# Hybrid layer: state-space mixer, top-1 expert feed-forward, attention, second feed-forward

A Trainium2 kernel in raw Bass, and a series of changes to it. Each change is traced through the code, then its result is given.

Each stage gives each engine that it uses its own program inside one `nc.Block()`, and counting semaphores order the engines against each other. `ffn_stage` normalises eight tiles of 128 tokens, routes each token to its top expert, scatters the rows to `slots_x`, and runs 23 tiles (8 shared, 15 routed) as a software pipeline over `ORDER`. In a pipeline step the tensor engine does gate-up for tile `s`, `down` for tile `s - 2`, and transposes for the neighbouring tiles, while the scalar and vector engines apply Silu, form the product and empty PSUM. `gu`, `pd`, `sg`, `h`, `xg`, `xgT` and `yout` alternate by parity, and the steps in `LOOP` are traced in pairs under `Fori`. `attention_stage` works through 24 score blocks per batch in numbered slots and near its end computes the statistics that the second feed-forward normalises with.

## The inputs

The reference program's inputs, by name, type and shape:

~~~text
L0_attn_a_hidden_states: float32 [4, 256, 256]
L0_attn_a_in_proj_w: float32 [1344, 256]
L0_attn_a_conv_w: float32 [768, 4]
L0_attn_a_conv_b: float32 [768]
L0_attn_a_dt_bias: float32 [64]
L0_attn_a_A_log: float32 [64]
L0_attn_a_D: float32 [64]
L0_attn_a_norm_w: float32 [512]
L0_attn_a_out_proj_w: float32 [256, 512]
L0_attn_b_wq: float32 [256, 256]
L0_attn_b_wk: float32 [64, 256]
L0_attn_b_wv: float32 [64, 256]
L0_attn_b_wo: float32 [256, 256]
L0_ffn_router_w: float32 [8, 256]
L0_ffn_gate_up_proj: float32 [8, 256, 1024]
L0_ffn_down_proj: float32 [8, 512, 256]
L0_ffn_shared_gate_w: float32 [256, 512]
L0_ffn_shared_up_w: float32 [256, 512]
L0_ffn_shared_down_w: float32 [512, 256]
~~~

## The kernel

This version passes the check below. Parts that the changes do not touch are left out, as marked.

~~~python
from contextlib import ExitStack
import concourse.bass as bass
from concourse import mybir
from concourse.alu_op_type import AluOpType as ALU
F32 = mybir.dt.float32
BF16 = mybir.dt.bfloat16
I32 = mybir.dt.int32
U32 = mybir.dt.uint32
ACT = mybir.ActivationFunctionType
AX = mybir.AxisListType
P = 128
B, L, D = 4, 256, 256
TOK = B * L
NT = TOK // P
KD = D // P
EPS = 1e-5
E, FI = 8, 512
KF = FI // P
SHARED = E
NR = NT + E - 1
NJ = NT + NR
class Steps:
    def __init__(self):
        self.n = 0
    def step(self):
        self.n += 1
        return 1
def ffn_stage(nc, x, W, tag, load_behind=None, out=None):
    with ExitStack() as ctx:
        def sb(name, shape, dt=F32):
            return ctx.enter_context(nc.sbuf_tensor(tag + name, shape, dt))
        def ps(name, shape, dt=F32):
            return ctx.enter_context(nc.psum_tensor(tag + name, shape, dt))
        def sem(name):
            return ctx.enter_context(nc.semaphore(tag + name))
        C = W["consts"]
# ... lines 37 to 78 left out
        logitT_ready = sem("logitT_ready")
        logit_in_psum = sem("logit_in_psum")
        top_ready = sem("top_ready")
        score_ready = sem("score_ready")
        onehot_ready = sem("onehot_ready")
        ranks_in_psum = sem("ranks_in_psum")
        route_ready = sem("route_ready")
        scattered = sem("scattered")
        gathered = [sem(f"gathered{t}") for t in range(NT)]
        xg_loaded = [sem(f"xg_loaded{i}") for i in range(2)]
        xgT_in_psum = sem("xgT_in_psum")
        xgT_ready = sem("xgT_ready")
        gu_ready = sem("gu_ready")
# ... lines 92 to 98 left out
        stored = sem("stored")
        y_stored = [sem(f"y_stored{i}") for i in range(2)]
        slots_x = W["slots_x"]
        slots_y = W["slots_y"]
        block = ctx.enter_context(nc.Block())
        LOOP = range(NT + 4, NJ - 1)
        ORDER = ([("shared", t) for t in range(5)] + [("routed", r) for r in range(12)] + [("shared", 5)]
                 + [("routed", r) for r in range(12, NR)] + [("shared", t) for t in range(6, NT)])
        STEP_OF = {tile: j for j, tile in enumerate(ORDER)}
        LOOP = range(10, 16)
        def routed(s):
            return ORDER[s][1] if 0 <= s < NJ and ORDER[s][0] == "routed" else None
        def steps(eng, step):
            for j in range(0, LOOP.start):
                step(j, j)
            with eng.Fori(0, len(LOOP) // 2) as i:
                for u in range(2):
                    step(2 * i + (LOOP.start + u), LOOP.start + u)
            for j in range(LOOP.stop, NJ + 2):
                step(j, j)
        @block.sync
        def _(sp):
            def load(r):
                sp.dma_start(xg[r % 2][:, :], slots_x[r * P:(r + 1) * P, :]).then_inc(xg_loaded[r % 2], 16)
            if load_behind:
                load_behind(sp)
            sp.wait_ge(scattered, 16 * NT)
            for r in range(2):
                load(r)
            for r in range(NR + 3):
                if r + 2 < NR:
                    sp.wait_ge(xgT_in_psum, r + 1)
                    load(r + 2)
                if r >= 3:
                    q = r - 3
                    sp.wait_ge(y_taken, STEP_OF["routed", q] + 1)
                    sp.dma_start(slots_y[q * P:(q + 1) * P, :], yout[q % 2][:, :]).then_inc(y_stored[q % 2], 16)
            if out is not None:
                for t in range(NT):
                    sp.wait_ge(x_ready, t + 1)
                    sp.dma_start(out[:, t, :], x[:, t, :]).then_inc(stored, 16)
                sp.wait_ge(stored, 16 * NT)
        @block.gpsimd
        def _(pool):
            pool.wait_ge(var_ready, 1)
            pool.tensor_tensor(rstd[:, :], vareps[:, :], C["minus_half"], ALU.pow).then_inc(rstd_ready, 1)
            for t in range(NT):
                pool.wait_ge(route_ready, 2 + t)
                pool.indirect_dma_start(out=slots_x, out_offset=bass.IndirectOffsetOnAxis(ap=slot[:, t:t + 1], axis=0),
                                        in_=xscaled[:, t, :], in_offset=None).then_inc(scattered, 16)
            pool.wait_ge(y_stored[0], 16 * ((NR + 1) // 2))
            pool.wait_ge(y_stored[1], 16 * (NR // 2))
            for t in range(NT):
                pool.indirect_dma_start(out=yback[:, t, :], out_offset=None, in_=slots_y,
                                        in_offset=bass.IndirectOffsetOnAxis(ap=slot[:, t:t + 1], axis=0)).then_inc(gathered[t], 16)
        @block.vector
        def _(dve):
            own = Steps()
            dve.tensor_scalar(vareps[:, :], meanvar[:, :, 1], EPS, None, ALU.add).then_inc(var_ready, 1)
            dve.wait_ge(rstd_ready, 1)
            for t in range(NT):
                dve.tensor_scalar(xn[:, t, :], x[:, t, :], meanvar[:, t, 0:1], rstd[:, t:t + 1],
                                  ALU.subtract, ALU.mult).then_inc(xn_ready, 1)
            dve.wait_ge(logitT_in_psum, 1)
            dve.tensor_copy(logitT[:, :], gu[1][0:E, :]).then_inc(logitT_ready, 1)
            dve.wait_ge(logit_in_psum, 1)
            dve.tensor_copy(logit[:, :, :], px[:, 0:NT * E].rearrange("p (t e) -> p t e", e=E)).then_inc(dve_done, own.step())
            dve.wait_ge(dve_done, own.n)
            dve.tensor_reduce(top[:, :], logit[:, :, :], AX.X, ALU.max).then_inc(top_ready, 1)
            dve.wait_ge(top_ready, 1)
            t3 = tmp[:, :].rearrange("p (t e) -> p t e", e=E)
            dve.tensor_tensor(onehot[:, :, :], logit[:, :, :], top[:, :].unsqueeze(2).broadcast_to([P, NT, E]), ALU.is_ge).then_inc(dve_done, own.step())
            dve.wait_ge(dve_done, own.n)
            dve.tensor_tensor(t3, onehot[:, :, :], C["weigh"], ALU.mult).then_inc(dve_done, own.step())
            dve.wait_ge(dve_done, own.n)
            dve.tensor_reduce(first[:, :], t3, AX.X, ALU.max).then_inc(dve_done, own.step())
            dve.wait_ge(dve_done, own.n)
            dve.tensor_tensor(onehot[:, :, :], t3, first[:, :].unsqueeze(2).broadcast_to([P, NT, E]), ALU.is_equal).then_inc(onehot_ready, 1)
            dve.wait_ge(onehot_ready, 1)
            dve.wait_ge(ranks_in_psum, 1)
            pr = pd[0]
            dve.tensor_copy(rank[:, :, :], pr[:, 0:NT * E].rearrange("p (t e) -> p t e", e=E)).then_inc(dve_done, own.step())
            dve.tensor_copy(counts[:, :, :], pr[:, NT * E:2 * NT * E].rearrange("p (t e) -> p t e", e=E)).then_inc(dve_done, own.step())
            dve.memset(before[:, 0, :], 0.0).then_inc(dve_done, own.step())
            for t in range(NT):
                dve.wait_ge(dve_done, own.n)
                dve.tensor_tensor(before[:, t + 1, :], before[:, t, :], counts[:, t, :], ALU.add).then_inc(dve_done, own.step())
            dve.wait_ge(dve_done, own.n)
            dve.tensor_tensor(t3, before[:, NT, :].unsqueeze(2).broadcast_to([P, E, NT]), C["steps"], ALU.is_gt).then_inc(dve_done, own.step())
            dve.wait_ge(dve_done, own.n)
            dve.tensor_reduce(tiles_of[:, :], t3, AX.X, ALU.add).then_inc(dve_done, own.step())
            dve.wait_ge(dve_done, own.n)
            dve.tensor_tensor(t3, tiles_of[:, :].unsqueeze(1).broadcast_to([P, E, E]), C["upto"], ALU.mult).then_inc(dve_done, own.step())
            dve.wait_ge(dve_done, own.n)
            dve.tensor_reduce(tile_end[:, :], t3, AX.X, ALU.add).then_inc(dve_done, own.step())
            dve.wait_ge(dve_done, own.n)
            dve.tensor_tensor(base[:, :], tile_end[:, :], tiles_of[:, :], ALU.subtract).then_inc(dve_done, own.step())
            dve.tensor_tensor(rank[:, :, :], rank[:, :, :], before[:, 0:NT, :], ALU.add).then_inc(dve_done, own.step())
            dve.tensor_tensor(cmp[:, :, :], tile_end[0:1, :].unsqueeze(1).broadcast_to([1, NR, E]), C["tile_no"], ALU.is_le).then_inc(dve_done, own.step())
            dve.wait_ge(dve_done, own.n)
            dve.scalar_tensor_tensor(t3, base[:, :].unsqueeze(1).broadcast_to([P, NT, E]), float(P), rank[:, :, :], ALU.mult, ALU.add).then_inc(dve_done, own.step())
            dve.tensor_reduce(expf[:, :], cmp[:, :, :], AX.X, ALU.add).then_inc(dve_done, own.step())
            dve.wait_ge(dve_done, own.n)
            dve.tensor_tensor(rank[:, :, :], t3, onehot[:, :, :], ALU.mult).then_inc(dve_done, own.step())
            dve.tensor_copy(expert[:, :], expf[:, :]).then_inc(dve_done, own.step())
            dve.wait_ge(dve_done, own.n)
            dve.tensor_reduce(slotf[:, :], rank[:, :, :], AX.X, ALU.add).then_inc(dve_done, own.step())
            dve.wait_ge(dve_done, own.n)
            dve.tensor_copy(slot[:, :], slotf[:, :]).then_inc(route_ready, 1)
            dve.wait_ge(score_ready, 1)
            for t in range(NT):
                dve.tensor_scalar(xscaled[:, t, :], xn[:, t, :], score[:, t:t + 1], None, ALU.mult).then_inc(route_ready, 1)
            def step(j, s):
                u = s % 2
                r1 = routed(s + 1)
                if r1 is not None:
                    dve.wait_ge(xgT_in_psum, j + (r1 + 1 - s))
                    dve.wait_ge(gu_ready, j)
                    dve.tensor_copy(xgT[r1 % 2][:, :, :], px[:, 0:D].rearrange("p (k n) -> p k n", k=KD)).then_inc(xgT_ready, 1)
                if s < NJ:
                    dve.wait_ge(silu_ready, j + 1)
                    if s >= 2:
                        dve.wait_ge(hT_in_psum, j - 1)
                    dve.tensor_tensor(h[u][:, :], sg[u][:, :], gu[u][:, FI:], ALU.mult).then_inc(h_ready, 1)
                if s >= 2:
                    dve.wait_ge(y_in_psum, j - 1)
                    r = routed(s - 2)
                    if r is None:
                        t = ORDER[s - 2][1]
                        dve.tensor_tensor(x[:, t, :], x[:, t, :], pd[u][:, 0:D], ALU.add).then_inc(y_taken, 1)
                    else:
                        if r >= 2:
                            dve.wait_ge(y_stored[r % 2], 8 * (j + (r - s - r % 2)))
                        dve.tensor_copy(yout[r % 2][:, :], pd[u][:, 0:D]).then_inc(y_taken, 1)
            steps(dve, step)
            dve.wait_ge(y_taken, NJ)
            for t in range(NT):
                dve.wait_ge(gathered[t], 16)
                dve.tensor_tensor(x[:, t, :], x[:, t, :], yback[:, t, :], ALU.add).then_inc(x_ready, 1)
        @block.scalar
        def _(act):
            for g in range(NT // 2):
                act.wait_ge(xnT_in_psum, g + 1)
                act.activation(xnT[:, :, 2 * g * P:2 * (g + 1) * P], gu[0][:, (g % 2) * 512:(g % 2) * 512 + 512].rearrange("p (k n) -> p k n", k=KD),
                               ACT.Copy).then_inc(xnT_ready, 1)
            act.wait_ge(top_ready, 1)
            act.activation(score[:, :], top[:, :], ACT.Sigmoid).then_inc(score_ready, 1)
            def step(j, s):
                u = s % 2
                if s < NJ:
                    act.wait_ge(gu_ready, j + 1)
                    if s >= 2:
                        act.wait_ge(h_ready, j - 1)
                    act.activation(sg[u][:, :], gu[u][:, 0:FI], ACT.Silu).then_inc(silu_ready, 1)
                if 1 <= s <= NJ:
                    act.wait_ge(hT_in_psum, j)
                    if s >= 3:
                        act.wait_ge(y_in_psum, j - 2)
                    act.activation(hT[(u + 1) % 2][:, :, :], pt[:, :].rearrange("p (k n) -> p k n", k=KF), ACT.Copy).then_inc(hT_ready, 1)
            steps(act, step)
        @block.tensor
        def _(pe):
# ... lines 261 to 276 left out
            def logits_to_tokens():
                pe.wait_ge(logitT_ready, 1)
                for t in range(NT):
                    mm = pe.transpose(px[:, t * E:(t + 1) * E], logitT[:, t * P:(t + 1) * P], ident[0:E, 0:E])
                mm.then_inc(logit_in_psum, 1)
            def ranks():
                pe.wait_ge(onehot_ready, 1)
                oh = onehot[:, :, :].rearrange("p t e -> p (t e)")
                pe.matmul(pd[0][:, 0:NT * E], C["below"], oh, start=True, stop=True)
                pe.matmul(pd[0][:, NT * E:2 * NT * E], C["ones"], oh, start=True, stop=True).then_inc(ranks_in_psum, 1)
            def gate_up(u, lhsT, e):
                for half in range(2):
                    cols = slice(half * FI, (half + 1) * FI)
                    for k in range(KD):
                        rhs = W["gate_up"][:, bass.ds(e, 1), k, cols].rearrange("p a n -> p (a n)")
                        mm = pe.matmul(gu[u][:, cols], lhsT(k), rhs, start=(k == 0), stop=(k == KD - 1))
                mm.then_inc(gu_ready, 1)
            def down(u, e):
                for k in range(KF):
                    rhs = W["down"][:, bass.ds(e, 1), k, :].rearrange("p a n -> p (a n)")
                    mm = pe.matmul(pd[u][:, 0:D], hT[u][:, k, :], rhs, start=(k == 0), stop=(k == KF - 1))
                mm.then_inc(y_in_psum, 1)
            def with_expert(r, may_be_unused, work, bank, done):
                e = pe.value_load(expert[0:1, bass.ds(r, 1)], min_val=0, max_val=E)
                if not may_be_unused:
                    work(e)
                    return
                with pe.If(e < E):
                    work(e)
                with pe.If(e > E - 1):
                    pe.matmul(bank[:, 0:E], ident, ident[:, 0:E], start=True, stop=True).then_inc(done, 1)
            def step(j, s):
                u = s % 2
                if s < NJ:
                    r = routed(s)
                    if s >= 2:
                        pe.wait_ge(h_ready, j - 1)
                    if r is None:
                        t = ORDER[s][1]
                        gate_up(u, lambda k: xnT[:, k, t * P:(t + 1) * P], SHARED)
                    else:
                        pe.wait_ge(xgT_ready, j + (r + 1 - s))
                        if r == 0:
                            pe.wait_ge(W["late_loads"][1], 32)
                        may_be_unused = r >= NT or s in LOOP and routed(LOOP.stop - 1) >= NT
                        with_expert(j + (r - s), may_be_unused, lambda e: gate_up(u, lambda k: xgT[r % 2][:, k, :], e), gu[u], gu_ready)
                if s == 0:
                    logits_to_tokens()
                if s == 1:
                    ranks()
                if s >= 2:
                    r = routed(s - 2)
                    pe.wait_ge(hT_ready, j - 1)
                    if s == 2:
                        pe.wait_ge(W["late_loads"][0], 16)
                    if s >= 4:
                        pe.wait_ge(y_taken, j - 3)
                    if r is None:
                        down(u, SHARED)
                    else:
                        may_be_unused = r >= NT or s in LOOP and routed(LOOP.stop - 3) >= NT
                        with_expert(j + (r - s), may_be_unused, lambda e: down(u, e), pd[u], y_in_psum)
                if 1 <= s <= NJ:
                    pe.wait_ge(h_ready, j)
                    for k in range(KF):
                        mm = pe.transpose(pt[:, k * P:(k + 1) * P], h[(u + 1) % 2][:, k * P:(k + 1) * P], ident)
                    mm.then_inc(hT_in_psum, 1)
                r1 = routed(s + 1)
                if r1 is not None:
                    pe.wait_ge(xg_loaded[r1 % 2], 8 * (j + (r1 + 2 - s - r1 % 2)))
                    if r1 >= 1:
                        pe.wait_ge(xgT_ready, j + (r1 - s))
                    for k in range(KD):
                        mm = pe.transpose(px[:, k * P:(k + 1) * P], xg[r1 % 2][:, k * P:(k + 1) * P], ident)
                    mm.then_inc(xgT_in_psum, 1)
            steps(pe, step)
H, HKV, HD = 32, 8, 8
G, HALF, REP = HKV // 2, 2, H // HKV
TS = L // P
ROWS = 64
TYPES = 6
QKV = (H + 2 * HKV) * HD
QK = (H + HKV) * HD
def attention_stage(nc, x, W, tag):
    with ExitStack() as ctx:
        def sb(name, shape, dt=F32):
            return ctx.enter_context(nc.sbuf_tensor(tag + name, shape, dt))
        def ps(name, shape, dt=F32):
            return ctx.enter_context(nc.psum_tensor(tag + name, shape, dt))
        def sem(name):
            return ctx.enter_context(nc.semaphore(tag + name))
        C = W["consts"]
        SB, FB, LAG = 3, 3, 2
        stats = sb("stats", [P, TS, 6])
        meanvar = sb("meanvar", [P, TS, 2])
        rstd = sb("rstd", [P, TS])
        vareps = sb("vareps", [P, TS])
        xn = sb("xn", [P, TS, D])
        xnT = sb("xnT", [P, KD, L])
        ropeA = sb("ropeA", [P, QK])
        ropeB = sb("ropeB", [P, QK])
# ... lines 378 to 383 left out
        V = [sb(f"V{i}", [P, TS, HKV, 32]) for i in range(3)]
# ... lines 385 to 421 left out
        BLOCKS = [(tt, kv, sbk) for tt in range(TS) for kv in range(HKV) for sbk in range(tt + 1)]
        NU = len(BLOCKS)
        ENDS = {b * NU + last + LAG: (HKV // 4) * TS * b + q for b in range(B)
                for q, last in enumerate(n for n, (tt, kv, sbk) in enumerate(BLOCKS) if kv % 4 == 3 and sbk == tt)}
        SLOTS = range(-1, B * NU + LAG + 4)
        SEQ = []
        def pieces(kind, b, t, who, slots_of_parts):
            SEQ.extend((kind, b, t, m, who, g) for m, g in enumerate(slots_of_parts))
        for nb in range(B):
            def at(*slots, first=None, second=None, third=None):
                if nb == 0:
                    return first or [-1] * len(slots)
                own = {1: second, 2: third}.get(nb) or slots
                return [(nb - 1) * NU + g for g in own]
            def rate(first, count, each):
                return [first + m // each for m in range(count)]
            pieces("xnT", nb, 0, "act", at(-2, second=[6]))
# ... lines 439 to 447 left out
            pieces("max1", nb, 1, "dve", at(9, 10, 10, 11, 12, 12, 13, 14, 14, 15, 16, 16, 17, 18, 18, 19,
                                            first=rate(0, 16, 2), second=rate(18, 16, 2)))
            pieces("qTb", nb, 1, "act", at(21, 21, first=[7, 7], second=[27, 27]))
        SEQ.sort(key=lambda f: f[5])
        GO = {g: [n for n, f in enumerate(SEQ) if f[5] == g] for g in SLOTS}
        NORM_AT = {-1: [1], **{(b - 1) * NU - 3: [b] for b in range(2, B)}}
        LATE_STATS = {(B - 1) * NU + 13 + t: t for t in range(NT - TS)}
        LATE_STATS.update({max(e for e, q in ENDS.items() if q == 2 * t + 1) + 3: t for t in range(NT - TS, NT)})
        def take_no(n):
            who = SEQ[n][4]
            return taken[who], sum(f[4] == who for f in SEQ[:n + 1])
        def place(*piece):
            return next(n for n, f in enumerate(SEQ) if f[:4] == piece)
        block = ctx.enter_context(nc.Block())
        @block.gpsimd
        def _(pool):
            for b in range(B):
                pool.wait_ge(var_ready, b + 1)
                pool.tensor_tensor(rstd[:, :], vareps[:, :], C["minus_half"][:, 0:TS], ALU.pow).then_inc(rstd_ready, 1)
                if b == 0:
                    for i in range(3):
                        if i < 2:
                            pool.memset(kz[i][:, :, :, :], 0.0).then_inc(blank, 1)
                        pool.memset(V[i][:, :, :, HD + 1:], 0.0).then_inc(blank, 1)
        @block.vector
        def _(dve):
            own = Steps()
            def normalise(b):
                for q in range(TS):
                    dve.bn_stats(stats[:, q, :], x[:, TS * b + q, :]).then_inc(dve_done, own.step())
                dve.wait_ge(dve_done, own.n)
                for q in range(TS):
                    dve.bn_aggr(meanvar[:, q, :], stats[:, q, :]).then_inc(dve_done, own.step())
                dve.wait_ge(dve_done, own.n)
                dve.tensor_scalar(vareps[:, :], meanvar[:, :, 1], EPS, None, ALU.add).then_inc(var_ready, 1)
                dve.wait_ge(rstd_ready, b + 1)
                if b >= 1:
                    dve.wait_ge(front_in_psum, place("xnT", b - 1, 1, 0) + 1)
                for q in range(TS):
                    dve.tensor_scalar(xn[:, q, :], x[:, TS * b + q, :], meanvar[:, q, 0:1], rstd[:, q:q + 1],
                                      ALU.subtract, ALU.mult).then_inc(xn_ready, 1)
            normalise(0)
            dve.tensor_copy(identb[:, :], C["ident"]).then_inc(tables_ready, 1)
            dve.tensor_copy(hide[:, :, :], C["hide"].unsqueeze(1).broadcast_to([P, HALF, P])).then_inc(tables_ready, 1)
            dve.memset(qs[:, :, :, TYPES * HD:], 0.0).then_inc(tables_ready, 1)
            dve.memset(ks[:, :, :, TYPES * HD + 3:], 0.0).then_inc(tables_ready, 1)
# ... lines 494 to 497 left out
            def front(n):
# ... lines 499 to 504 left out
                if kind == "qkv":
# ... lines 506 to 508 left out
                    rb = ropeB[:, :].rearrange("p (h j) -> p h j", j=2)
                    dve.tensor_tensor(ropeA[:, :], src[:, 0:QK], cosT, ALU.mult).then_inc(dve_done, own.step())
                    dve.tensor_tensor(rb[:, :, 0], qk[:, :, 1], sn[:, :, 0], ALU.mult).then_inc(dve_done, own.step())
                    dve.tensor_tensor(rb[:, :, 1], qk[:, :, 0], sn[:, :, 1], ALU.mult).then_inc(dve_done, own.step())
                    if b >= 3:
                        dve.wait_ge(pv_done, (b - 2) * NU)
                    dve.wait_ge(dve_done, own.n)
                    dve.tensor_copy(V[b % 3][:, t, :, 0:HD], src[:, QK:QKV].rearrange("p (h d) -> p h d", d=HD)).then_inc(tk, 1)
                    dve.tensor_tensor(ropeA[:, :], ropeA[:, :], ropeB[:, :], ALU.add).then_inc(dve_done, own.step())
                    dve.wait_ge(dve_done, own.n)
                    if TS * b + t >= 1:
# ... lines 520 to 540 left out
                if (kind == "max0" and m == G * REP // 2 - 1) or (kind == "max1" and m == G * REP - 1):
                    at = TYPES * HD
                    dve.wait_ge(tk, no)
                    dve.tensor_scalar(qs[:, t, :, at], top[:, t, :], -1.0, None, ALU.mult).then_inc(dve_done, own.step())
                    dve.wait_ge(dve_done, own.n)
                    dve.scalar_tensor_tensor(rest[:, :], top[:, t, :], -1.0, qs[:, t, :, at], ALU.mult, ALU.subtract).then_inc(dve_done, own.step())
                    dve.wait_ge(dve_done, own.n)
                    dve.tensor_copy(qs[:, t, :, at + 1], rest[:, :]).then_inc(dve_done, own.step())
                    dve.wait_ge(dve_done, own.n)
                    dve.tensor_tensor(qs[:, t, :, at + 2], rest[:, :], qs[:, t, :, at + 1], ALU.subtract).then_inc(max_rows_ready[t], 1)
            def tail(g):
# ... lines 552 to 568 left out
                if ENDS.get(g - 3, 0) % 2:
                    t = ENDS[g - 3] // 2
                    dve.wait_ge(wo_in_psum, t + 1)
                    dve.tensor_tensor(x[:, t, :], x[:, t, :], ot[:, 0:D], ALU.add).then_inc(x_ready, 1)
            for g in SLOTS:
                for n in GO[g]:
# ... lines 575 to 579 left out
                if t is not None:
                    dve.wait_ge(x_ready, t + 1)
                    dve.bn_stats(W["stats"][:, t, :], x[:, t, :]).then_inc(dve_done, own.step())
                    dve.wait_ge(dve_done, own.n)
                    dve.bn_aggr(W["meanvar"][:, t, :], W["stats"][:, t, :]).then_inc(dve_done, own.step())
        @block.scalar
        def _(act):
            def copy_q1(n):
                kind, b, t = SEQ[n][:3]
                if kind == "qkv":
                    act.wait_ge(parts_ready, TS * b + t + 1)
                    if b >= 1:
                        act.wait_ge(front_in_psum, place("qTb", b - 1, t, 1) + 1)
                    q1 = parts[:, 0, 0:H * HD].rearrange("p (h d) -> p h d", d=HD).unsqueeze(2).broadcast_to([P, H, 3, HD])
                    act.activation(qs[:, t, :, 0:3 * HD].rearrange("p h (r d) -> p h r d", d=HD), q1, ACT.Copy).then_inc(q1_copied, 1)
            def front(n):
                kind, b, t, m, who, _ = SEQ[n]
                if who != "act":
                    return
                src = pf[n % FB]
                act.wait_ge(front_in_psum, n + 1)
                tk = take_no(n)[0]
                if kind in ("kT", "qTb") and b >= 2:
                    act.wait_ge(scores_ready, (b - 1) * NU)
                if kind == "xnT":
                    act.activation(xnT[:, :, t * P:(t + 1) * P], src[:, 0:KD * P].rearrange("p (k n) -> p k n", k=KD), ACT.Copy).then_inc(tk, 1)
                if kind == "kT":
                    act.wait_ge(blank, 1 + 2 * (b % 2))
                    kT = src[:, 0:G * P // 2].bitcast(BF16).rearrange("p (g n) -> p g n", g=G)
                    act.activation(kz[b % 2][0:ROWS, :, 0, t * P:(t + 1) * P], kT[0:ROWS], ACT.Copy).then_inc(kz_half, 1)
                    act.activation(kz[b % 2][ROWS:P, :, 1, t * P:(t + 1) * P], kT[ROWS:P], ACT.Copy).then_inc(tk, 1)
                if kind in ("qTa", "qTb"):
                    dst = qTa if kind == "qTa" else qTb[b % 2][:, :, :, :].rearrange("p g i n -> p (g i) n")
                    act.activation(dst[:, 8 * m:8 * m + 8, t * P:(t + 1) * P], src[:, :].bitcast(BF16).rearrange("p (g n) -> p g n", g=8), ACT.Copy).then_inc(tk, 1)
            for g in SLOTS:
                if 0 <= g < B * NU:
                    act.wait_ge(scores_ready, g + 1)
                    if g >= SB:
                        act.wait_ge(pv_done, g - SB + 1)
                    act.activation(probs[g % SB][:, :], sT[g % SB][:, :], ACT.Exp).then_inc(probs_ready, 1)
                if g >= 1:
                    for n in GO[g - 1]:
                        copy_q1(n)
                for n in GO[g]:
                    if g == -1:
                        copy_q1(n)
                    front(n)
                if g in ENDS:
                    q = ENDS[g]
                    act.wait_ge(pv_done, g - LAG + 1)
                    if q >= 1:
                        act.wait_ge(o_in_psum, q)
                    act.activation(oT[:, :, :], po[:, :].rearrange("p (i t) -> p i t", i=REP), ACT.Copy).then_inc(oT_ready, 1)
        @block.tensor
        def _(pe):
# ... lines 635 to 692 left out
            def weigh(g):
                b = g // NU
                tt, kv, sbk = BLOCKS[g % NU]
                pe.wait_ge(probs_ready, g + 1)
                if (kv % 4, sbk) == (0, 0) and g >= 1:
                    pe.wait_ge(oT_ready, ENDS[max(e for e in ENDS if e < g + LAG)] + 1)
                pe.matmul(po[32 * (kv % 4):32 * (kv % 4) + 32, :], V[b % 3][:, sbk, kv, :], probs[g % SB][:, :],
                          start=(sbk == 0), stop=(sbk == tt)).then_inc(pv_done, 1)
            def tail(g):
                if g - 1 in ENDS:
                    q = ENDS[g - 1]
                    pe.wait_ge(oT_ready, q + 1)
                    if q >= 2 and q % 2 == 0:
                        pe.wait_ge(x_ready, q // 2)
                    if q % 2 == 1:
                        pe.wait_ge(y_ready, q)
# ... lines 709 to 734 left out
D_IN, HEADS, PD, NS, TAPS = 512, 64, 8, 128, 4
Q = 32
CB_ = D_IN // P
NB = CB_ + 2
NCH = L // Q
CPT = P // Q
HG = HEADS // CPT
PAD = TAPS - 1
def ssd_stage(nc, x, W, tag, load):
    with ExitStack() as ctx:
        def sb(name, shape, dt=F32):
            return ctx.enter_context(nc.sbuf_tensor(tag + name, shape, dt))
        def ps(name, shape, dt=F32):
            return ctx.enter_context(nc.psum_tensor(tag + name, shape, dt))
        def sem(name):
            return ctx.enter_context(nc.semaphore(tag + name))
        C = W["consts"]
# ... lines 752 to 759 left out
        CT = [sb(f"CT{i}", [P, L]) for i in range(2)]
# ... lines 761 to 775 left out
        S = [sb(f"S{i}", [P, D_IN]) for i in range(2)]
# ... lines 777 to 830 left out
        SEQ = ([("xnT", 0, q, "act", -1) for q in range(NT // 2)] + [("dtT", 0, 0, "act", -1)]
# ... lines 832 to 840 left out
        GO = {g: [n for n, f in enumerate(SEQ) if f[4] == g] for g in range(-1, B * NCH + 4)}
        def take_no(n):
            who = SEQ[n][3]
            return taken[who], sum(f[3] == who for f in SEQ[:n + 1])
        def place(kind, b, t=0):
            return next(n for n, f in enumerate(SEQ) if f[:3] == (kind, b, t))
        NG = B * NCH
        SLOTS = range(-1, NG + 4)
        def tile_at(g, after):
            T = (g - after) // CPT - 1
            return T if (g - after) % CPT == 0 and 0 <= T < NT else None
        block = ctx.enter_context(nc.Block())
        @block.sync
        def _(sp):
            load(sp)
        @block.gpsimd
        def _(pool):
            pool.memset(raw[:, :, 0:PAD], 0.0).then_inc(prepared, 1)
            pool.memset(zerob[:, :], 0.0).then_inc(prepared, 1)
            pool.wait_ge(W["loaded"]["common"], 16)
            pool.wait_ge(var_ready, 1)
            pool.tensor_tensor(rstd[:, :], vareps[:, :], C["minus_half"], ALU.pow).then_inc(rstd_ready, 1)
            for i in range(3):
                pool.memset(xbd[i], 0.0).then_inc(prepared, 1)
                pool.memset(Bz[i][:, :, :], 0.0).then_inc(prepared, 1)
            pool.wait_ge(W["loaded"]["for_ssd"], 16)
            pool.wait_ge(dAq_ready, 1)
            for g in SLOTS:
                if 0 <= g < NG:
                    if g >= 2:
                        pool.wait_ge(seg_ready, g - 1)
                    pool.tensor_tensor(spread[g % 2][:, :, :], dAq[:, g, :].unsqueeze(2).broadcast_to([P, HG, Q]),
                                       C["tri"].unsqueeze(1).broadcast_to([P, HG, Q]), ALU.mult).then_inc(spread_ready, 1)
                g1 = g - 1
                if 0 <= g1 < NG and 1 <= g1 % NCH < NCH - 1:
                    b, c = g1 // NCH, g1 % NCH
                    pool.wait_ge(state_ready, b * (NCH - 1) + c)
                    dec = chdec[:, c % CPT, g1 // CPT, :].unsqueeze(2).broadcast_to([P, HEADS, PD])
                    pool.tensor_tensor(Sd[:, :].rearrange("p (h d) -> p h d", d=PD), S[c % 2][:, :].rearrange("p (h d) -> p h d", d=PD),
                                       dec, ALU.mult).then_inc(decayed, 1)
                T = tile_at(g, 2)
                if T is not None:
                    pool.wait_ge(msq_ready, T + 1)
                    pool.tensor_tensor(rms[:, :], msq[:, :], C["minus_half"][:, 0:1], ALU.pow).then_inc(rms_ready, 1)
        @block.vector
        def _(dve):
            own = Steps()
            dve.memset(W["zeros"], 0.0).then_inc(W["zeros_ready"], 1)
            for t in range(NT):
                if t % 2 == 0:
                    dve.wait_ge(W["loaded"]["x"][t // 2], 16)
                dve.bn_stats(stats[:, t, :], x[:, t, :]).then_inc(dve_done, own.step())
            dve.wait_ge(dve_done, own.n)
            for t in range(NT):
                dve.bn_aggr(meanvar[:, t, :], stats[:, t, :]).then_inc(dve_done, own.step())
            dve.wait_ge(dve_done, own.n)
            dve.tensor_scalar(vareps[:, :], meanvar[:, :, 1], EPS, None, ALU.add).then_inc(var_ready, 1)
            dve.wait_ge(rstd_ready, 1)
            for t in range(NT):
                dve.tensor_scalar(xn[:, t, :], x[:, t, :], meanvar[:, t, 0:1], rstd[:, t:t + 1],
                                  ALU.subtract, ALU.mult).then_inc(xn_ready, 1)
            dve.wait_ge(act_done, 1)
            dve.tensor_scalar(negA[:, :], Arow[:, :], -1.0, None, ALU.mult).then_inc(dve_done, own.step())
            dve.wait_ge(dve_done, own.n)
            dve.wait_ge(W["loaded"]["for_ssd"], 16)
            dve.wait_ge(prepared, 8)
            def front(n):
                kind, b, t = SEQ[n][:3]
                src = pf[n % 2]
                if kind == "dtT":
                    dve.wait_ge(soft_ready, 1)
                    dve.tensor_tensor(dtT[:, :], dtT[:, :], dtpos[:, :], ALU.add).then_inc(dtT_ready, 1)
                if kind == "conv":
                    dve.wait_ge(*take_no(n))
# ... lines 915 to 924 left out
                if kind == "dt":
# ... lines 926 to 928 left out
                    dve.wait_ge(*take_no(n))
                    dve.tensor_tensor(dA[:, :, :], dt[:, :, :], negA[:, :].unsqueeze(1).broadcast_to([P, NT, HEADS]), ALU.mult).then_inc(dA_ready, 1)
                    dve.wait_ge(dA_ready, 1)
                    for c4 in range(CPT):
# ... lines 933 to 948 left out
                if kind == "xtok":
                    T = TS * b + t
# ... lines 951 to 954 left out
                    dve.tensor_tensor(xdt[:, :].rearrange("p (h d) -> p h d", d=PD), xt, dt[:, T, :].unsqueeze(2).broadcast_to([P, HEADS, PD]),
                                      ALU.mult).then_inc(xdt_ready, 1)
                    dve.tensor_tensor(xD[T % 3][:, :].rearrange("p (h d) -> p h d", d=PD), xt, C["D"].unsqueeze(2).broadcast_to([P, HEADS, PD]),
                                      ALU.mult).then_inc(take_no(n)[0], 1)
# ... lines 959 to 970 left out
            for g in SLOTS:
# ... lines 972 to 997 left out
                T = tile_at(g, 0)
# ... lines 999 to 1012 left out
                T = tile_at(g, 2)
# ... lines 1014 to 1016 left out
                T = tile_at(g, 3)
# ... lines 1018 to 1028 left out
        def _(act):
# ... lines 1030 to 1032 left out
            def front(n):
# ... lines 1034 to 1070 left out
                if kind == "btok":
                    T = TS * b + t
# ... lines 1073 to 1079 left out
            for g in SLOTS:
# ... lines 1081 to 1085 left out
                T = tile_at(g, 1)
# ... lines 1087 to 1091 left out
                T = tile_at(g, 2)
# ... lines 1093 to 1098 left out
        def _(pe):
# ... lines 1100 to 1147 left out
            for g in SLOTS:
# ... lines 1149 to 1182 left out
                T = tile_at(g, 1)
# ... lines 1184 to 1190 left out
                T = tile_at(g, 2)
# ... lines 1192 to 1197 left out
COMMON = [("ident", P), ("ones", P), ("below", P), ("minus_half", NT), ("weigh", NT * E), ("steps", E * NT),
          ("upto", E * E), ("tile_no", NR * E)]
FOR_SSD = [("tri", Q), ("behind", P), ("upto_t", P), ("rows_of", CPT * P), ("A_log", HEADS), ("D", HEADS), ("dt_bias", 1),
           ("conv_w", NB * TAPS), ("conv_b", NB), ("norm_w", CB_)]
FOR_ATT = [("hide", P), ("cos", TS * QK), ("sin", TS * QK)]
LATE = 3
def views(buffer, fields):
    got, at = {}, 0
    for name, width in fields:
        got[name] = buffer[:, at:at + width]
        at += width
    return got
def width_of(fields):
    return sum(width for _, width in fields)
def hybrid_layer(nc, hidden, ssd_in, ssd_out, qkv, wo, gate_up, down, router, common, for_ssd, for_att, out):
    slots_x = nc.dram_tensor("slots_x", [NR * P, D], F32).ap()
    slots_y = nc.dram_tensor("slots_y", [NR * P, D], F32).ap()
    with ExitStack() as ctx:
        def sb(stack, name, shape):
            return stack.enter_context(nc.sbuf_tensor(name, shape, F32))
        def sem(name):
            return ctx.enter_context(nc.semaphore(name))
# ... lines 1220 to 1230 left out
        C = views(common_sb, COMMON)
# ... lines 1232 to 1237 left out
        W = dict(**norm, consts=C, slots_x=slots_x, slots_y=slots_y, gate_up=gate_up_sb, router=router_sb)
# ... lines 1239 to 1261 left out
                def _(sp):
                    sp.wait_ge(slots_cleared, 16)
                    sp.wait_ge(expert_loads, 32)
# ... lines 1265 to 1272 left out
        def load_behind(sp):
            sp.dma_start(down_sb[:, E, :, :], down[:, E, :, :]).then_inc(late_loads[0], 16)
            sp.dma_start(gate_up_sb[:, 0:LATE, :, :], gate_up[:, 0:LATE, :, :]).then_inc(late_loads[1], 16)
            sp.dma_start(down_sb[:, 0:E, :, :], down[:, 0:E, :, :]).then_inc(late_loads[1], 16)
            sp.dma_start(qkv_sb[:, :, :], qkv).then_inc(att_loads, 16)
            sp.dma_start(wo_sb[:, :, :], wo).then_inc(att_loads, 16)
            sp.dma_start(for_att_sb[:, :], for_att).then_inc(att_loads, 16)
# ... lines 1280 to 1283 left out
            def _(sp):
                sp.wait_ge(att_loads, 48)
        attention_stage(nc, x, dict(**norm, consts={**C, **att}, qkv=qkv_sb, wo=wo_sb), "att_")
        ffn_stage(nc, x, W, "ffn2_", out=out)
def kernel(**inputs):
# ... lines 1289 to 1291 left out
    def given(name):
        return np.asarray(inputs["L0_" + name])
    def chunks(w, rows):
        return w.reshape(rows, P, -1).transpose(1, 0, 2)
    k = np.arange(P)
    same = k[:, None] // Q == k[None, :] // Q
    tables = {
        "ident": np.eye(P), "ones": np.ones((P, P)), "below": k[:, None] < k[None, :],
        "minus_half": np.full((P, NT), -0.5),
        "weigh": np.tile(float(E) - np.arange(E), (P, NT)),
        "steps": np.tile(float(P) * np.arange(NT), (P, E)),
        "upto": np.tile((np.arange(E)[None, :] <= np.arange(E)[:, None]).reshape(-1), (P, 1)),
        "tile_no": np.tile(np.repeat(np.arange(float(NR)), E), (P, 1)),
        "tri": k[:, None] % Q <= np.arange(Q)[None, :],
        "behind": same & (k[:, None] > k[None, :]), "upto_t": same & (k[:, None] <= k[None, :]),
        "rows_of": np.concatenate([np.tile((k[:, None] // Q == q), (1, P)) for q in range(CPT)], 1),
# ... lines 1308 to 1315 left out
    tables.update({
        "A_log": np.tile(given("attn_a_A_log"), (P, 1)), "D": np.tile(given("attn_a_D"), (P, 1)),
        "dt_bias": np.tile(given("attn_a_dt_bias"), P // HEADS)[:, None],
# ... lines 1319 to 1321 left out
    def packed(fields):
        return np.concatenate([np.asarray(tables[name], np.float32) for name, _ in fields], 1)
# ... lines 1324 to 1338 left out
    for name, a in arrays.items():
        feed[name] = np.ascontiguousarray(a)
        args.append(nc.dram_tensor(name, feed[name].shape, mybir.dt.from_np(feed[name].dtype), kind="ExternalInput").ap())
    args.append(nc.dram_tensor("out", (P, NT, D), F32, kind="ExternalOutput").ap())
# ... lines 1343 to 1346 left out
~~~

## The check

Each version is built for the chip and then run in the instruction-level simulator with its race detector on. The run must end, and the outputs must be finite and agree with the reference within bounds. A version can fail by a data race (a PSUM bank conflict among them), a semaphore race, a deadlock, NaN or inf, wrong values, a read of memory that it has not written, or a refusal by the build. The simulator fills memory that was never written with NaN and refuses most reads of bytes that still belong to an earlier tile.

## Change 1, to the kernel above

~~~diff
--- before.py
+++ after.py
@@ -102,14 +102,14 @@
         slots_y = W["slots_y"]
         block = ctx.enter_context(nc.Block())
         LOOP = range(NT + 4, NJ - 1)
-        ORDER = ([("shared", t) for t in range(5)] + [("routed", r) for r in range(12)] + [("shared", 5)]
-                 + [("routed", r) for r in range(12, NR)] + [("shared", t) for t in range(6, NT)])
+        ORDER = ([("shared", t) for t in range(5)] + [("routed", r) for r in range(NR)]
+                 + [("shared", t) for t in range(5, NT)])
         STEP_OF = {tile: j for j, tile in enumerate(ORDER)}
-        LOOP = range(10, 16)
+        LOOP = range(10, 18)
         def routed(s):
             return ORDER[s][1] if 0 <= s < NJ and ORDER[s][0] == "routed" else None
-        def steps(eng, step):
-            for j in range(0, LOOP.start):
+        def steps(eng, step, first=0):
+            for j in range(first, LOOP.start):
                 step(j, j)
             with eng.Fori(0, len(LOOP) // 2) as i:
                 for u in range(2):
@@ -159,6 +159,28 @@
             for t in range(NT):
                 dve.tensor_scalar(xn[:, t, :], x[:, t, :], meanvar[:, t, 0:1], rstd[:, t:t + 1],
                                   ALU.subtract, ALU.mult).then_inc(xn_ready, 1)
+            def step(j, s):
+                u = s % 2
+                r1 = routed(s + 1)
+                if r1 is not None:
+                    dve.wait_ge(xgT_in_psum, j + (r1 + 1 - s))
+                    dve.wait_ge(gu_ready, j)
+                    dve.tensor_copy(xgT[r1 % 2][:, :, :], px[:, 0:D].rearrange("p (k n) -> p k n", k=KD)).then_inc(xgT_ready, 1)
+                if s < NJ:
+                    dve.wait_ge(silu_ready, j + 1)
+                    if s >= 2:
+                        dve.wait_ge(hT_in_psum, j - 1)
+                    dve.tensor_tensor(h[u][:, :], sg[u][:, :], gu[u][:, FI:], ALU.mult).then_inc(h_ready, 1)
+                if s >= 2:
+                    dve.wait_ge(y_in_psum, j - 1)
+                    r = routed(s - 2)
+                    if r is None:
+                        t = ORDER[s - 2][1]
+                        dve.tensor_tensor(x[:, t, :], x[:, t, :], pd[u][:, 0:D], ALU.add).then_inc(y_taken, 1)
+                    else:
+                        if r >= 2:
+                            dve.wait_ge(y_stored[r % 2], 8 * (j + (r - s - r % 2)))
+                        dve.tensor_copy(yout[r % 2][:, :], pd[u][:, 0:D]).then_inc(y_taken, 1)
             dve.wait_ge(logitT_in_psum, 1)
             dve.tensor_copy(logitT[:, :], gu[1][0:E, :]).then_inc(logitT_ready, 1)
             dve.wait_ge(logit_in_psum, 1)
~~~

The change moves shared tile 5 behind all the routed tiles, lengthens `LOOP` to `range(10, 18)`, gives `steps` a `first` argument, and adds an earlier copy of the vector engine's `step`. Two things are to be checked: whether every step of the new `LOOP` has the same tile kinds and buffer parities as the step traced for it, and whether the waits on `y_stored` and `xgT_in_psum` form no cycle.

The new `ORDER` puts routed tile r at step r + 5 and shared tiles 5 to 7 at steps 20 to 22. `LOOP` has eight steps, so `Fori` makes four trips over the steps traced for `s` = 10 and 11. For `s` from 10 to 17 the tiles at `s`, `s + 1` and `s - 2` are routed 5 to 12, 6 to 13 and 3 to 10. Their distances from `s` stay -5, -4 and -7, and parities repeat every two steps. `routed(17)` = 12 and `routed(15)` = 10 are both at least 8, so both traced steps hold the unused-tile branch. The added `step` is rebound before any call.

SP stores tile q behind `load(q + 5)`, which waits until tile q + 3 is transposed. That ends tensor step q + 7, which needs vector work through step q + 6. The store's own `y_taken` count, q + 6, is raised in vector step q + 7. The vector engine asks for that store at step q + 9, before it reuses `yout[q % 2]`. In step s the vector engine also waits for the transposes that end tensor step s; these need vector work through step s - 1, and a load that stands behind a store needing vector step s - 3. Each of these waits leads back to an earlier vector step, so no cycle closes.

Verdict: it passes the check.

Result: the version passed the check.

## Change 2, on top of change 1

~~~diff
--- before.py
+++ after.py
@@ -102,14 +102,14 @@
         slots_y = W["slots_y"]
         block = ctx.enter_context(nc.Block())
         LOOP = range(NT + 4, NJ - 1)
-        ORDER = ([("shared", t) for t in range(5)] + [("routed", r) for r in range(NR)]
-                 + [("shared", t) for t in range(5, NT)])
+        ORDER = ([("shared", t) for t in range(5)] + [("routed", r) for r in range(12)] + [("shared", 5)]
+                 + [("routed", r) for r in range(12, NR)] + [("shared", t) for t in range(6, NT)])
         STEP_OF = {tile: j for j, tile in enumerate(ORDER)}
-        LOOP = range(10, 18)
+        LOOP = range(10, 16)
         def routed(s):
             return ORDER[s][1] if 0 <= s < NJ and ORDER[s][0] == "routed" else None
-        def steps(eng, step, first=0):
-            for j in range(first, LOOP.start):
+        def steps(eng, step):
+            for j in range(0, LOOP.start):
                 step(j, j)
             with eng.Fori(0, len(LOOP) // 2) as i:
                 for u in range(2):
@@ -196,6 +196,7 @@
             dve.tensor_reduce(first[:, :], t3, AX.X, ALU.max).then_inc(dve_done, own.step())
             dve.wait_ge(dve_done, own.n)
             dve.tensor_tensor(onehot[:, :, :], t3, first[:, :].unsqueeze(2).broadcast_to([P, NT, E]), ALU.is_equal).then_inc(onehot_ready, 1)
+            step(0, 0)
             dve.wait_ge(onehot_ready, 1)
             dve.wait_ge(ranks_in_psum, 1)
             pr = pd[0]
@@ -342,6 +343,14 @@
                             pe.wait_ge(W["late_loads"][1], 32)
                         may_be_unused = r >= NT or s in LOOP and routed(LOOP.stop - 1) >= NT
                         with_expert(j + (r - s), may_be_unused, lambda e: gate_up(u, lambda k: xgT[r % 2][:, k, :], e), gu[u], gu_ready)
+                r1 = routed(s + 1)
+                if r1 is not None:
+                    pe.wait_ge(xg_loaded[r1 % 2], 8 * (j + (r1 + 2 - s - r1 % 2)))
+                    if r1 >= 1:
+                        pe.wait_ge(xgT_ready, j + (r1 - s))
+                    for k in range(KD):
+                        mm = pe.transpose(px[:, k * P:(k + 1) * P], xg[r1 % 2][:, k * P:(k + 1) * P], ident)
+                    mm.then_inc(xgT_in_psum, 1)
                 if s == 0:
                     logits_to_tokens()
                 if s == 1:
@@ -363,14 +372,6 @@
                     for k in range(KF):
                         mm = pe.transpose(pt[:, k * P:(k + 1) * P], h[(u + 1) % 2][:, k * P:(k + 1) * P], ident)
                     mm.then_inc(hT_in_psum, 1)
-                r1 = routed(s + 1)
-                if r1 is not None:
-                    pe.wait_ge(xg_loaded[r1 % 2], 8 * (j + (r1 + 2 - s - r1 % 2)))
-                    if r1 >= 1:
-                        pe.wait_ge(xgT_ready, j + (r1 - s))
-                    for k in range(KD):
-                        mm = pe.transpose(px[:, k * P:(k + 1) * P], xg[r1 % 2][:, k * P:(k + 1) * P], ident)
-                    mm.then_inc(xgT_in_psum, 1)
             steps(pe, step)
 H, HKV, HD = 32, 8, 8
 G, HALF, REP = HKV // 2, 2, H // HKV
~~~

The change restores the earlier `ORDER`, `LOOP` and `steps`, calls `step(0, 0)` on the vector engine ahead of the ranks, and moves the `xg` transposes forward in the tensor engine's `step`. Two things are to be checked: whether the moved transposes write `px` only after its previous contents were read, and whether `h_ready` rises exactly once for each step that the vector engine's program runs.

`px` first holds the logits, which the vector engine copies out before the routing. The first moved transposes, for routed tile 0 at `s` = 4, wait for `xg_loaded[0]` at 16. That load follows `scattered` at 128, which follows `route_ready`. For later tiles `pe.wait_ge(xgT_ready, j + (r1 - s))` asks for r1 copies, so tile r1 - 1 has left `px`. This place holds.

`step(0, 0)` raises `h_ready` before the vector engine reads `pd[0]`, and `steps(dve, step)` runs step 0 again: 24 increments for 23 steps. The tensor engine's step 2 asks for `h_ready` at 1, `hT_ready` at 1 and the shared `down` load. None of these follows the copies of `rank` and `counts`, and no printed wait of the tensor engine in `ffn_stage` names `dve_done`.

So `down(u, SHARED)` writes columns 0 to 255 of `pd[0]` unordered with copies that read columns 0 to 127. The Trainium skill's PSUM page forbids two engines in one bank and quadrant at once. The repeated step also misreads `sg[0]`, but it stands behind the whole routing, so the bank is met first.

Verdict: it fails with a data race.

Result: the version failed with a data race.

~~~text
PsumBankConflict: PSUM bank conflict (core 0): PE WRITE(ffn1_pd0) and the earlier DVE READ(ffn1_pd0) both use PSUM bank 5, partitions 0-31, and nothing orders them: the earlier instruction is DVE instruction #481 and engine PE is only synchronized with DVE instructions through #479. Two engines may not access one 2048-byte PSUM bank within the same 32-partition quadrant at the same time, reads included and whether or not their bytes overlap (here partitions 0-127 on DVE and 0-127 on PE): the bank is one single-ported RAM per partition and the hardware does not arbitrate. On trn2 the NEFF runs to completion and NRT reports TRAINIUM_NC_ERROR_TYPE_PSUM_COLLISION (NRT_EXEC_COMPLETED_WITH_ERR, code 1004), a colliding read can return corrupted data and a colliding Activation or DVE write is mostly dropped; measured for every pairing of a PE write, an Activation read or write and a DVE read or write in one block, clean across quadrants and across banks. Order the two with a semaphore wait, or put them on different banks. (neuron-cc's scheduler fences such pairs, in a pass concourse does not run; Tile serializes the accesses to each PSUM bank.)
[cut]
~~~

## Change 3, on top of change 1

~~~diff
--- before.py
+++ after.py
@@ -82,6 +82,7 @@
         score_ready = sem("score_ready")
         onehot_ready = sem("onehot_ready")
         ranks_in_psum = sem("ranks_in_psum")
+        ranks_taken = sem("ranks_taken")
         route_ready = sem("route_ready")
         scattered = sem("scattered")
         gathered = [sem(f"gathered{t}") for t in range(NT)]
@@ -196,16 +197,19 @@
             dve.tensor_reduce(first[:, :], t3, AX.X, ALU.max).then_inc(dve_done, own.step())
             dve.wait_ge(dve_done, own.n)
             dve.tensor_tensor(onehot[:, :, :], t3, first[:, :].unsqueeze(2).broadcast_to([P, NT, E]), ALU.is_equal).then_inc(onehot_ready, 1)
+            step(0, 0)
             dve.wait_ge(onehot_ready, 1)
             dve.wait_ge(ranks_in_psum, 1)
             pr = pd[0]
             dve.tensor_copy(rank[:, :, :], pr[:, 0:NT * E].rearrange("p (t e) -> p t e", e=E)).then_inc(dve_done, own.step())
-            dve.tensor_copy(counts[:, :, :], pr[:, NT * E:2 * NT * E].rearrange("p (t e) -> p t e", e=E)).then_inc(dve_done, own.step())
+            dve.tensor_copy(counts[:, :, :], pr[:, NT * E:2 * NT * E].rearrange("p (t e) -> p t e", e=E)).then_inc(ranks_taken, 1)
             dve.memset(before[:, 0, :], 0.0).then_inc(dve_done, own.step())
+            dve.wait_ge(ranks_taken, 1)
             for t in range(NT):
                 dve.wait_ge(dve_done, own.n)
                 dve.tensor_tensor(before[:, t + 1, :], before[:, t, :], counts[:, t, :], ALU.add).then_inc(dve_done, own.step())
             dve.wait_ge(dve_done, own.n)
+            step(1, 1)
             dve.tensor_tensor(t3, before[:, NT, :].unsqueeze(2).broadcast_to([P, E, NT]), C["steps"], ALU.is_gt).then_inc(dve_done, own.step())
             dve.wait_ge(dve_done, own.n)
             dve.tensor_reduce(tiles_of[:, :], t3, AX.X, ALU.add).then_inc(dve_done, own.step())
@@ -257,6 +261,11 @@
             for t in range(NT):
                 dve.wait_ge(gathered[t], 16)
                 dve.tensor_tensor(x[:, t, :], x[:, t, :], yback[:, t, :], ALU.add).then_inc(x_ready, 1)
+                if out is None:
+                    dve.wait_ge(x_ready, t + 1)
+                    dve.bn_stats(W["stats"][:, t, :], x[:, t, :]).then_inc(dve_done, own.step())
+                    dve.wait_ge(dve_done, own.n)
+                    dve.bn_aggr(meanvar[:, t, :], W["stats"][:, t, :]).then_inc(dve_done, own.step())
         @block.scalar
         def _(act):
             for g in range(NT // 2):
@@ -342,6 +351,14 @@
                             pe.wait_ge(W["late_loads"][1], 32)
                         may_be_unused = r >= NT or s in LOOP and routed(LOOP.stop - 1) >= NT
                         with_expert(j + (r - s), may_be_unused, lambda e: gate_up(u, lambda k: xgT[r % 2][:, k, :], e), gu[u], gu_ready)
+                r1 = routed(s + 1)
+                if r1 is not None:
+                    pe.wait_ge(xg_loaded[r1 % 2], 8 * (j + (r1 + 2 - s - r1 % 2)))
+                    if r1 >= 1:
+                        pe.wait_ge(xgT_ready, j + (r1 - s))
+                    for k in range(KD):
+                        mm = pe.transpose(px[:, k * P:(k + 1) * P], xg[r1 % 2][:, k * P:(k + 1) * P], ident)
+                    mm.then_inc(xgT_in_psum, 1)
                 if s == 0:
                     logits_to_tokens()
                 if s == 1:
@@ -351,6 +368,7 @@
                     pe.wait_ge(hT_ready, j - 1)
                     if s == 2:
                         pe.wait_ge(W["late_loads"][0], 16)
+                        pe.wait_ge(ranks_taken, 1)
                     if s >= 4:
                         pe.wait_ge(y_taken, j - 3)
                     if r is None:
@@ -363,14 +381,6 @@
                     for k in range(KF):
                         mm = pe.transpose(pt[:, k * P:(k + 1) * P], h[(u + 1) % 2][:, k * P:(k + 1) * P], ident)
                     mm.then_inc(hT_in_psum, 1)
-                r1 = routed(s + 1)
-                if r1 is not None:
-                    pe.wait_ge(xg_loaded[r1 % 2], 8 * (j + (r1 + 2 - s - r1 % 2)))
-                    if r1 >= 1:
-                        pe.wait_ge(xgT_ready, j + (r1 - s))
-                    for k in range(KD):
-                        mm = pe.transpose(px[:, k * P:(k + 1) * P], xg[r1 % 2][:, k * P:(k + 1) * P], ident)
-                    mm.then_inc(xgT_in_psum, 1)
             steps(pe, step)
 H, HKV, HD = 32, 8, 8
 G, HALF, REP = HKV // 2, 2, H // HKV
@@ -389,8 +399,7 @@
             return ctx.enter_context(nc.semaphore(tag + name))
         C = W["consts"]
         SB, FB, LAG = 3, 3, 2
-        stats = sb("stats", [P, TS, 6])
-        meanvar = sb("meanvar", [P, TS, 2])
+        meanvar = W["meanvar"]
         rstd = sb("rstd", [P, TS])
         vareps = sb("vareps", [P, TS])
         xn = sb("xn", [P, TS, D])
@@ -495,18 +504,12 @@
         def _(dve):
             own = Steps()
             def normalise(b):
-                for q in range(TS):
-                    dve.bn_stats(stats[:, q, :], x[:, TS * b + q, :]).then_inc(dve_done, own.step())
-                dve.wait_ge(dve_done, own.n)
-                for q in range(TS):
-                    dve.bn_aggr(meanvar[:, q, :], stats[:, q, :]).then_inc(dve_done, own.step())
-                dve.wait_ge(dve_done, own.n)
-                dve.tensor_scalar(vareps[:, :], meanvar[:, :, 1], EPS, None, ALU.add).then_inc(var_ready, 1)
+                dve.tensor_scalar(vareps[:, :], meanvar[:, TS * b:TS * (b + 1), 1], EPS, None, ALU.add).then_inc(var_ready, 1)
                 dve.wait_ge(rstd_ready, b + 1)
                 if b >= 1:
                     dve.wait_ge(front_in_psum, place("xnT", b - 1, 1, 0) + 1)
                 for q in range(TS):
-                    dve.tensor_scalar(xn[:, q, :], x[:, TS * b + q, :], meanvar[:, q, 0:1], rstd[:, q:q + 1],
+                    dve.tensor_scalar(xn[:, q, :], x[:, TS * b + q, :], meanvar[:, TS * b + q, 0:1], rstd[:, q:q + 1],
                                       ALU.subtract, ALU.mult).then_inc(xn_ready, 1)
             normalise(0)
             dve.tensor_copy(identb[:, :], C["ident"]).then_inc(tables_ready, 1)
~~~

The change runs `step(0, 0)` and `step(1, 1)` amid the routing, guards `pd[0]` with `ranks_taken`, moves the `xg` transposes forward, and has attention use statistics computed by `ffn_stage`. Two things are to be checked: whether `h_ready` rises once per step across the early calls and `steps(dve, step)`, and whether `normalise` reads each row of `W["meanvar"]` after `ffn_stage` fills it and before `LATE_STATS` overwrites it.

`step(0, 0)` and `step(1, 1)` bring `h_ready` to 2 during the routing. `steps(dve, step)` passes no `first`, whose default is 0, so the vector engine runs steps 0 and 1 again: 25 increments for 23 steps.

The scalar engine's step 2 waits for `gu_ready` at 3 and `h_ready` at 1, then its Silu overwrites `sg[0]`. The tensor engine's step 2 also asks `h_ready` for 1 before `gate_up` refills `gu[0]`. The early calls satisfy both. The repeated step 0 waits for `silu_ready` at 1, met since the first call, and reads `sg[0]` as the first input of its product. No wait orders that read with the Silu of step 2. `gu[0][:, FI:]`, the second input of the same instruction, is exposed likewise.

`ffn_stage` fills all eight rows of statistics at the end of its vector program. `normalise` reads them ahead of the slots and at slots -1, 21 and 45, while `LATE_STATS` starts at slot 84. That place holds; the unordered read of `sg[0]` is a data race.

Verdict: it fails with a data race.

Result: the version failed with a data race.

~~~text
RaceCondition: Single-core race (core 0)
READ(ffn1_sg0) without proper synchronization with prior op WRITE(ffn1_sg0) which is Activation instruction #172, but this READ is only synchronized with Activation instructions through #170.
Prior Instruction I-2870 : ACT Activation wait:S[ffn1_h_ready]>=1 out=[dt.float32@ffn1_sg0_set:[[512, 128], [1, 512]]] in=[dt.float32@ffn1_gu0_set:[[1024, 128], [1, 512]], 0, 1, 0] func=ActivationFunctionType.Silu  update:S[ffn1_silu_ready]++1
Current Instruction I-2656 : DVE TensorTensor wait:S[ffn1_silu_ready]>=1 out=[dt.float32@ffn1_h0_set:[[512, 128], [1, 512]]] in=[dt.float32@ffn1_sg0_set:[[512, 128], [1, 512]], dt.float32@ffn1_gu0_set+512:[[1024, 128], [1, 512]]] op=AluOpType.mult  update:S[ffn1_h_ready]++1
~~~
